# A change to a kernel

A Trainium2 kernel in raw Bass. Each change is traced through the code before it is run; then its result is given, and at the end why.

## The inputs

From the reference program:

~~~python
kernel_name = 'mk_gnn_resnorm_d2_gnn_r8_8c7efd'
~~~

The reference program's inputs, by name, type and shape:

~~~text
x: float32 [6250, 160]
src: int32 [200000]
dst: int32 [200000]
edge_attr_4: float32 [200000, 4]
edge_attr_8: float32 [200000, 8]
node_vec1: float32 [6250, 1]
L0_gnn_W_sc_s: float32 [64, 64]
L0_gnn_W_sc_v: float32 [32, 32]
L0_gnn_W1_s: float32 [64, 64]
L0_gnn_W1_v: float32 [32, 32]
L0_gnn_W2_s: float32 [96, 64]
L0_gnn_W2_v: float32 [96, 32]
L0_gnn_W3: float32 [96, 1]
L0_gnn_fcW1: float32 [8, 64]
L0_gnn_fcW2: float32 [64, 192]
L1_gnn_W1: float32 [64, 64]
L1_gnn_W2: float32 [32, 64]
L1_gnn_W3: float32 [64, 32]
L1_gnn_W4: float32 [32, 32]
L1_gnn_W5: float32 [32, 32]
L1_gnn_Ws: float32 [64, 64]
L1_gnn_Wv: float32 [32, 32]
~~~

## The kernel

This version passes the check below. Parts that the changes do not touch are left out, as marked.

~~~python
from contextlib import ExitStack
import numpy as np
import concourse.bass as bass
from concourse import mybir
ALU = mybir.AluOpType
ACT = mybir.ActivationFunctionType
F32 = mybir.dt.float32
I32 = mybir.dt.int32
BF16 = mybir.dt.bfloat16
AX = mybir.AxisListType
P = 128
NODES, EDGES = 6250, 200000
MUL0, MUL1 = 64, 32
D = MUL0 + 3 * MUL1
NY = 4
RAD, HID = 8, 64
WNUM = 2 * MUL0 + 2 * MUL1
CH = 7
CHUNK = CH * P
NCH = -(-EDGES // CHUNK)
RING = 4
assert NCH % RING == 0
TILES = NCH * CH
EPAD = TILES * P
WIN = P // NY
FRONT = (CH + 1) // 2
SPAN = FRONT * P
G = 7
NT = -(-NODES // P)
NG = NT // G
PAIRS = [(a, b) for b in range(3) for a in range(3)]
TERMS = len(PAIRS) - 1
K_HALF = TERMS * RAD
assert 2 * K_HALF <= P
STEP_EDGES = RING * CHUNK
SUB = RAD * STEP_EDGES // P
XT_RING = 3
assert NG * G == NT and NG % XT_RING == 1
DVE_SHARE = 4
LOOPS = NCH // RING
ROW = NY * D
BLOCKS = ROW // P
PIECE = 512
TOTAL_ROWS = (LOOPS - 1) * PIECE
BATCH = 5
EARLY, LATE = 2, (LOOPS - 1) // BATCH - 2
EARLY_NODES = EARLY * BATCH * PIECE // NY
assert TOTAL_ROWS >= (NODES + WIN) * NY
PROD = 2 * D
OUTS = (1 + D, D)
INV3, INV6 = 1 / np.sqrt(3.0), 1 / np.sqrt(6.0)
MIX = 1 / np.sqrt(MUL0 + MUL1)
C1 = np.sqrt(3.0 / (MUL0 + 2 * MUL1))
LIN_S, LIN_V = 1 / np.sqrt(MUL0), 1 / np.sqrt(MUL1)
NEIGHBORS = 10.0
EPS = 1e-5
TURN = 2 * np.pi
TURN_HI = 6.28125
TURN_MID = float(np.float32(TURN - TURN_HI))
TURN_LO = float(TURN - TURN_HI - TURN_MID)
ROUND = 1.5 * 2.0**23
PI_IN = 3.1415925
def split_in_three(nc, dve, value, rest, parts):
    nc.vector.tensor_copy(parts[:, 0, :], value)
    dve.drain()
    nc.vector.tensor_tensor(rest, value, parts[:, 0, :], ALU.subtract)
    dve.drain()
    nc.vector.tensor_copy(parts[:, 1, :], rest)
    dve.drain()
    nc.vector.tensor_tensor(rest, rest, parts[:, 1, :], ALU.subtract)
    dve.drain()
    return nc.vector.tensor_copy(parts[:, 2, :], rest)
def store_parts(eng, keep, i, b, parts, stored):
    eng.dma_start(keep["radial_parts"].rearrange("(l a p j) -> l p a j", a=3, p=P, j=SUB)[
        bass.ds(i * 3 + b, 1)].rearrange("l p a j -> (l p) a j"), parts).then_inc(stored, 16)
def load_and_embed(nc, io, keep):
    with ExitStack() as ctx:
        def sb(name, shape, dt=F32):
            return ctx.enter_context(nc.sbuf_tensor(name, shape, dt))
        def sem(name):
            return ctx.enter_context(nc.semaphore(name))
# ... lines 82 to 85 left out
        map0_scale = sb("map0_scale", [P, BLOCKS, 1])
        dst_int = sb("dst_int", [P, TILES], I32)
        dst_chunks = sb("dst_chunks", [NCH // 2, 2, CHUNK], I32)
        warm = sb("warm", [P, 1])
        raw = sb("first_raw", [P, 2 * SUB])
        rest = sb("first_rest", [P, 2 * SUB])
        parts = sb("first_parts", [P, 3, 2 * SUB], BF16)
        fc1_rows = sb("fc1_rows", [P, 2 * HID])
        fc1_masks = sb("fc1_masks", [P, 3])
        fc1_rest = sb("fc1_rest", [P, 2 * HID])
        fc1_parts = sb("fc1_parts", [P, 3, 2 * HID], BF16)
        range_rows = sb("range_rows", [NCH // 2, 2, 2], I32)
        least = sb("least", [P, 2, 2 * LOOPS])
        banks = ctx.enter_context(nc.psum_tensor("embed_banks", [P, G, 512], F32))
        embed_in = sem("embed_in")
        embed_scaled = sem("embed_scaled")
        weights_in = sem("weights_in")
        attr_in = sem("attr_in")
        xt_in = [sem(f"xt_in_slot{h}_") for h in range(XT_RING)]
        embedded = sem("embedded")
        rows_out = sem("rows_out")
        self_out = sem("self_out")
        rows_stored = sem("rows_stored")
        zeros_made = sem("zeros_made")
        chunks_in = sem("chunks_in")
        ranges_made = sem("ranges_made")
        ranges_stored = sem("ranges_stored")
        ranges_in = sem("ranges_in")
        dst_in = sem("dst_in")
        src_in = sem("src_in")
        y_front_in = sem("y_front_in")
        raw_in = sem("first_raw_in")
        split = sem("first_split")
        parts_stored = sem("first_parts_stored")
        block = ctx.enter_context(nc.Block())
        weights = (("map0", keep["map0"]), ("map0_scale", map0_scale), ("fc1_rows", fc1_rows), ("fc1_masks", fc1_masks), ("fc2", keep["fc2"]),
                   ("window_nodes", keep["window_nodes"]), ("identity", keep["identity"]),
                   ("harmonic_mask", keep["harmonic_mask"]))
        @block.sync
        def _(sp):
            def load_columns(g):
                h, cols = g % XT_RING, slice(g * (G * P), (g + 1) * (G * P))
                sp.dma_start(xt_a[:, h, :], io["x_t"][0:P, cols]).then_inc(xt_in[h], 16)
                sp.dma_start(xt_b[:, h, :], io["x_t"][P:D, cols]).then_inc(xt_in[h], 16)
            def clear(k):
                rows = keep["total0"][k * (BATCH * PIECE):(k + 1) * (BATCH * PIECE), :]
                sp.dma_start(rows.rearrange("(k p r) f -> p k (r f)", p=P, r=PIECE // P),
                             keep["zeros"][:].unsqueeze(1).broadcast_to([P, BATCH, PIECE // P * D])
                             ).then_inc(keep["early_zeros"], 16)
            sp.dma_start(embed_a[:], io["embed_a"]).then_inc(embed_in, 16)
            sp.dma_start(embed_b[:], io["embed_b"]).then_inc(embed_in, 16)
            load_columns(0)
            sp.dma_start(keep["attr"][:], io["attr"]).then_inc(attr_in, 16)
            load_columns(1)
            load_columns(2)
            for name, place in weights:
                sp.dma_start(place[:], io[name]).then_inc(weights_in, 16)
            for i in range(2):
                sp.dma_start(raw[:, i * SUB:(i + 1) * SUB], io["radial"][i]).then_inc(raw_in, 16)
            for g in range(XT_RING, NG):
                sp.wait_ge(embedded, (g - XT_RING + 1) * G)
                load_columns(g)
            sp.wait_ge(split, 1)
            for i in range(2):
                for b in range(3):
                    store_parts(sp, keep, i, b, parts[:, :, i * SUB:(i + 1) * SUB], parts_stored)
            sp.wait_ge(zeros_made, 1)
            clear(0)
            sp.wait_ge(rows_stored, 16 * NG)
            for k in range(1, EARLY):
                clear(k)
            sp.dma_start(keep["y"][:, TILES // 2:, :], io["y"][:, TILES // 2:, :]).then_inc(keep["y_in"], 16)
            sp.wait_ge(parts_stored, 32 * 3)
        @block.tensor
        def _(pe):
            pe.wait_ge(embed_scaled, 2)
            def embed_group(g, i, h):
                pe.wait_ge(xt_in[h], i * 32 + 32)
                for t in range(G):
                    pe.wait_ge(self_out, g * G + (t + 1))
                    out = banks[:, t, 0:2 * D].rearrange("p (a f) -> p a f", a=2)
                    cols = slice(t * P, t * P + P)
                    pe.matmul(out[:, :, 0:P], xt_a[:, h, cols], embed_a[:], start=True, stop=True)
                    pe.matmul(out[:, :, P:], xt_b[:, h, cols], embed_b[:], start=True, stop=True).then_inc(embedded, 1)
            with pe.Fori(0, NG // XT_RING) as i:
                for h in range(XT_RING):
                    embed_group(i * XT_RING + h, i, h)
            embed_group(NG - 1, NG // XT_RING, 0)
        @block.scalar
        def _(act):
            act.wait_ge(zeros_made, 1)
            nc.scalar.activation(warm[:], keep["zeros"][:, 0:1], ACT.Copy)
            act.wait_ge(attr_in, 16)
            with act.Fori(0, NG) as g:
                for t in range(G):
                    n = g * G + t
                    act.wait_ge(embedded, n + 1)
                    nc.scalar.activation(keep["rows"][:, bass.ds(n, 1), :].rearrange("p t f -> p (t f)"),
                                         banks[:, t, 0:D], ACT.Copy, scale=keep["attr"][:, bass.ds(n, 1)]
                                         ).then_inc(rows_out, 1)
                act.wait_ge(rows_out, g * G + G)
                act.dma_start(keep["src_table"].rearrange("(t p) f -> p t f", p=P)[:, bass.ds(g * G, G), :],
                              keep["rows"][:, bass.ds(g * G, G), :]).then_inc(rows_stored, 16)
            act.wait_ge(rows_stored, 16 * NG)
        @block.vector
        def _(dve):
            nc.vector.memset(keep["zeros"][:], 0.0).then_inc(zeros_made, 1)
            nc.vector.memset(least[:], float(NODES))
            dve.sem_inc(self_out, G)
            dve.wait_ge(embed_in, 32)
            nc.vector.tensor_scalar(embed_a[0:MUL0], embed_a[0:MUL0], float(LIN_S), None, ALU.mult)
            nc.vector.tensor_scalar(embed_a[MUL0:], embed_a[MUL0:], float(LIN_V), None,
                                    ALU.mult).then_inc(embed_scaled, 1)
            nc.vector.tensor_scalar(embed_b[:], embed_b[:], float(LIN_V), None, ALU.mult).then_inc(embed_scaled, 1)
            dve.wait_ge(chunks_in, 16)
            nc.vector.tensor_reduce(range_rows[:, :, 0], dst_chunks[:], AX.X, ALU.min)
            nc.vector.tensor_reduce(range_rows[:, :, 1], dst_chunks[:], AX.X, ALU.max).then_inc(ranges_made, 1)
            dve.wait_ge(attr_in, 16)
            def take_self(groups):
                with dve.Fori(*groups) as g:
                    for t in range(G):
                        n = g * G + t
                        dve.wait_ge(rows_out, n + 1)
                        nc.vector.tensor_scalar(keep["sc"][:, bass.ds(n, 1), :].rearrange("p t f -> p (t f)"),
                                                banks[:, t, D:2 * D], keep["attr"][:, bass.ds(n, 1)], None,
                                                ALU.mult).then_inc(self_out, 1)
            take_self((0, 2))
            dve.wait_ge(raw_in, 32)
# ... lines 214 to 217 left out
            dve.drain()
            nc.vector.tensor_reduce(least[:, 0, 0:LOOPS], keep["first_node"][:].rearrange("p (l r) -> p l r", r=RING),
                                    AX.X, ALU.min)
            reach, at = 1, 0
            while reach < LOOPS:
                dve.drain()
                nc.vector.tensor_tensor(least[:, 1 - at, 0:LOOPS], least[:, at, 0:LOOPS],
                                        least[:, at, reach:reach + LOOPS], ALU.min)
                reach, at = 2 * reach, 1 - at
            for first, then in ((1 / P, -(P - 1) / (2 * P)), (1.0, ROUND), (1.0, -ROUND)):
                dve.drain()
                nc.vector.tensor_scalar(least[:, at, 0:LOOPS], least[:, at, 0:LOOPS], first, then, ALU.mult, ALU.add)
            dve.drain()
            nc.vector.tensor_copy(keep["ready"][:], least[:, at, 0:LOOPS])
            take_self((3, 4))
            dve.wait_ge(dst_in, 16)
            nc.vector.tensor_copy(keep["dst"][:], dst_int[:])
            take_self((4, 5))
            dve.wait_ge(weights_in, 16 * len(weights))
            nc.vector.tensor_scalar(keep["fc2"][:], keep["fc2"][:], float(1 / np.sqrt(HID)), None, ALU.mult)
            split_in_three(nc, dve, fc1_rows[:], fc1_rest[:], fc1_parts)
            dve.drain()
            nc.vector.tensor_scalar(fc1_rows[:], fc1_parts[:, 0, :], fc1_masks[:, 0:1], None, ALU.mult)
            dve.drain()
            nc.vector.scalar_tensor_tensor(fc1_rows[:], fc1_parts[:, 1, :], fc1_masks[:, 1:2], fc1_rows[:],
                                           ALU.mult, ALU.add)
            dve.drain()
            nc.vector.scalar_tensor_tensor(keep["fc1"][:], fc1_parts[:, 2, :], fc1_masks[:, 2:3], fc1_rows[:],
                                           ALU.mult, ALU.add)
            nc.vector.tensor_tensor(keep["map0"][:], keep["map0"][:],
                                    map0_scale[:].broadcast_to([P, BLOCKS, OUTS[0]]), ALU.mult)
            dve.drain()
            nc.vector.tensor_scalar(keep["map0"][:, :, 0:1], keep["map0"][:, :, 0:1], 0.1, None, ALU.mult)
            take_self((5, NG))
        @block.gpsimd
        def _(pool):
            pool.dma_start(dst_chunks[:], io["dst_chunks"]).then_inc(chunks_in, 16)
            pool.dma_start(keep["src"][:], io["src"]).then_inc(src_in, 16)
            pool.dma_start(dst_int[:], io["dst"]).then_inc(dst_in, 16)
            pool.wait_ge(ranges_made, 1)
            pool.dma_start(keep["range_table"].rearrange("a (p q) -> (a p) q", q=4),
                           range_rows[:].rearrange("p a b -> p (a b)")).then_inc(ranges_stored, 16)
            pool.wait_ge(ranges_stored, 16)
            pool.dma_start(keep["ranges"][:], keep["range_table"].broadcast_to([P, 2 * NCH])).then_inc(ranges_in, 16)
            pool.wait_ge(embedded, 3 * G)
            pool.dma_start(keep["y"][:, 0:TILES // 2, :], io["y"][:, 0:TILES // 2, :]).then_inc(y_front_in, 16)
            pool.wait_ge(y_front_in, 16)
            pool.wait_ge(src_in, 16)
            pool.wait_ge(dst_in, 16)
            pool.wait_ge(ranges_in, 16)
def sum_over_edges(nc, io, keep, layer, result=None):
    weighted = layer == 0
# ... lines 270 to 272 left out
    with ExitStack() as ctx:
        def sb(name, shape, dt=F32):
            return ctx.enter_context(nc.sbuf_tensor(f"{name}{layer}", shape, dt))
        def sem(name):
            return ctx.enter_context(nc.semaphore(f"{name}{layer}"))
        def psum(name, shape):
            return ctx.enter_context(nc.psum_tensor(f"{name}{layer}", shape, F32))
# ... lines 280 to 347 left out
        block = ctx.enter_context(nc.Block())
        node_map = keep["map0"] if weighted else keep["map1"]
        outs = OUTS[layer]
        results = map_bank[:, P:P + outs]
        banks_of = [[0, 1], [4, 5], [6], [2, 3]]
        NB = len(banks_of)
        def node_counter(eng, name):
            counter = eng.alloc_register(f"{name}{layer}")
            eng.reg_mov(counter, 0)
            return counter
        def tile_of(eng, counter):
            return eng.snap(counter, min_val=0, max_val=NT - 1)
        def if_ready(eng, i, counter, work):
            ready = eng.value_load(keep["ready"][0:1, bass.ds(i, 1)])
            tile = tile_of(eng, counter)
            with eng.If(ready > tile):
                work(tile)
                eng.reg_add(counter, counter, 1)
        def if_begun(eng, begun, counter, work):
            first, tile = eng.snap(begun), tile_of(eng, counter)
            with eng.If(first > tile):
                work(tile)
                eng.reg_add(counter, counter, 1)
        def if_group(eng, counted, counter, work):
            tiles, group = eng.snap(counted), eng.snap(counter, min_val=0, max_val=NG - 1)
            with eng.If(tiles >= group * G + G):
                work(group)
                eng.reg_add(counter, counter, 1)
        def over_rest(eng, counter, *works):
            with eng.Fori(tile_of(eng, counter), NT) as tile:
                for work in works:
                    work(tile)
        def over_chunks(eng, step):
            with eng.Fori(0, NCH // RING - 1) as i:
                for h in range(RING):
                    step(i * RING + h, i, h)
            for h in range(RING):
                step(NCH - RING + h, NCH // RING - 1, h)
        def is_last(c, ahead):
            return isinstance(c, int) and c + ahead >= NCH
        def lap(i, h, ring):
            return i * (RING // ring) + (h // ring + 1)
        def bounds(eng, c, addressed=False):
            known = dict(min_val=0, max_val=NODES - 1) if addressed else {}
            lo = eng.value_load(keep["ranges"][0:1, bass.ds(c * 2, 1)], **known)
            hi = eng.value_load(keep["ranges"][0:1, bass.ds(c * 2 + 1, 1)], **known)
            return lo, hi
        def stage_indices(copy, c, h):
            copy(indices[:, h, :], keep["src"][:, bass.ds(c * CH, CH)]).then_inc(indices_ready, 1)
        @block.gpsimd
        def _(pool):
            def gather(c, h):
                pool.wait_ge(indices_ready, c + 1)
                pool.sem_inc(gathers_begun, 1)
                for k in range(CH):
                    pool.indirect_dma_start(
                        gathered[:, h, k, :], None, table,
                        bass.IndirectOffsetOnAxis(indices[:, h, k:k + 1], axis=0),
                    ).then_inc(rows_in[h], 16)
            for c in range(RING):
                gather(c, c)
            def gather_ahead(c, i, h):
                if is_last(c, RING):
                    return
                if weighted:
                    pool.wait_ge(w_used, (c + 1) * NB)
                else:
                    pool.wait_ge(chunk_summed, c + 1)
                gather(c + RING, h)
            over_chunks(pool, gather_ahead)
        @block.sync
        def _(sp):
            passes = sp.alloc_register(f"sp_passes{layer}")
            sp.reg_mov(passes, 0)
            if weighted:
                sp.wait_ge(keep["early_zeros"], 16 * EARLY)
            sp.dma_start(slab[:], total[0:P, :]).then_inc(slab_stored, 16)
            begun = node_counter(sp, "sp_begun")
            def load_node(tile):
                n = sp.snap(passes)
                sp.wait_ge(slab_stored, n * 16 + 16)
                sp.sem_inc(totals_complete, 1)
                sp.wait_ge(transposed, tile + 1)
                sp.dma_start(sums[:], total[0:NT * P * NY, :].rearrange("(t p d) f -> t p (d f)", p=P, d=NY)[
                    bass.ds(tile, 1)].rearrange("t p f -> p (t f)")).then_inc(sums_in, 16)
            def add_windows(c, early=False):
                lo, hi = bounds(sp, c, addressed=True)
                if early:
                    with sp.If(hi >= EARLY_NODES - WIN):
                        sp.wait_ge(zeros_in_loop, 16 * BATCH * LATE)
                        sp.sem_inc(late_rows_seen, 1)
                with sp.Fori(lo, hi + 1, WIN) as base:
                    n = sp.snap(passes)
                    rows = total[bass.ds(base * NY, P), :]
                    sp.wait_ge(slab_stored, n * 16 + 16)
                    sp.dma_start(slab[:], rows).then_inc(slab_in, 16)
                    sp.wait_ge(window_added, n + 2)
                    sp.dma_start(rows, slab[:]).then_inc(slab_stored, 16)
                    sp.reg_add(passes, passes, 1)
            def loop_step(i, early=False):
                if_ready(sp, i, begun, load_node)
                for h in range(RING):
                    add_windows(i * RING + h, early)
            if weighted:
                with sp.Fori(0, LATE) as i:
                    loop_step(i, early=True)
                sp.wait_ge(zeros_in_loop, 16 * BATCH * LATE)
            with sp.Fori(LATE if weighted else 0, LOOPS) as i:
                loop_step(i)
            over_rest(sp, begun, load_node)
            n = sp.snap(passes)
            sp.wait_ge(slab_stored, n * 16 + 16)
            sp.sem_inc(all_stored, 1)
        @block.tensor
        def _(pe):
            def make_hidden(c, i, h):
                pe.wait_ge(radial_in[h % 2], lap(i, h, 2) * 16)
                if not (isinstance(c, int) and c == 0):
                    pe.wait_ge(hid_active, c)
                pe.matmul(hid_bank[:, 0:SPAN], keep["fc1"][:], radial[:, h % 2, :],
                          start=True, stop=True).then_inc(hid_ready, 1)
# ... lines 469 to 486 left out
            def sum_window(h, n, made, count):
                pe.wait_ge(window_added, n + 1)
                pe.wait_ge(made, count + 1)
                for k in range(CH):
                    mm = pe.matmul(window[:, 0:width], spread[:, h % 2, k, :],
                                   product[:, h % 2, k, :] if weighted else gathered[:, h, k, :],
                                   start=(k == 0), stop=(k == CH - 1))
                mm.then_inc(window_ready, 1)
                pe.reg_add(passes, passes, 1)
            def sum_windows(c, i, h):
                if not weighted:
                    pe.wait_ge(rows_in[h], lap(i, h, RING) * (16 * CH))
                sum_window(h, pe.snap(passes), spread_ready, c)
                lo, hi = bounds(pe, c)
                with pe.If(hi - lo >= WIN):
                    with pe.Fori(lo + WIN, hi + 1, WIN):
                        sum_window(h, pe.snap(passes), more_spread, pe.snap(extra))
                        pe.reg_add(extra, extra, 1)
            def turn_node(tile):
                pe.wait_ge(sums_in, tile * 16 + 16)
                pe.wait_ge(results_out, tile + 1)
                for k in range(BLOCKS):
                    out = turn_bank[:, k * P:(k + 1) * P] if k < BLOCKS - 1 else map_bank[:, 0:P]
                    mm = pe.transpose(out, sums[:, k * P:(k + 1) * P], keep["identity"][:])
                mm.then_inc(transposed, 1)
            def map_node(tile):
                pe.wait_ge(turned_out, tile + 1)
                for k in range(BLOCKS):
                    mm = pe.matmul(results, turned[:, k * P:(k + 1) * P], node_map[:, k, :],
                                   start=(k == 0), stop=(k == BLOCKS - 1))
                mm.then_inc(mapped, 1)
# ... lines 518 to 523 left out
            def step(c, i, h):
                if weighted and not is_last(c, 1):
                    make_weights(c + 1)
                if weighted and not is_last(c, 2):
                    make_hidden(c + 2, i, h + 2)
                sum_windows(c, i, h)
                if h == 1:
                    if_ready(pe, i, begun, turn_node)
                if h == 2:
                    if_begun(pe, begun, done, map_node)
# ... lines 534 to 536 left out
        def _(act):
            def turn_out(tile):
                act.wait_ge(transposed, tile + 2)
                nc.scalar.copy(turned[:, 0:512], turn_bank[:])
                nc.scalar.copy(turned[:, 512:], map_bank[:, 0:P]).then_inc(turned_out, 1)
            def take_results(tile):
                act.wait_ge(mapped, tile + 1)
                if weighted:
                    nc.scalar.copy(keep["rows"][:, bass.ds(tile, 1), :].rearrange("p t f -> p (t f)"), results[:, 1:])
                    nc.scalar.copy(keep["angle"][:, bass.ds(tile, 1)], results[:, 0:1]).then_inc(results_out, 1)
                else:
                    act.wait_ge(relus_used, tile + 1)
                    nc.scalar.activation(relus[:], results, ACT.Relu).then_inc(results_out, 1)
# ... lines 550 to 553 left out
                def close_node(tile):
                    act.wait_ge(var_ready, tile + 1)
                    nc.scalar.activation(norm[:, 1:2], norm[:, 0:1], ACT.Sqrt).then_inc(std_ready, 1)
                    act.wait_ge(normed, tile + 1)
                    act.dma_start(result.rearrange("(t p) f -> p t f", p=P)[:, bass.ds(tile, 1), :],
                                  keep["rows"][:, bass.ds(tile, 1), :]).then_inc(result_stored, 16)
# ... lines 560 to 575 left out
            def load_radial(i, h):
                i, h = i + h // RING, h % RING
                if h == 0 and not isinstance(i, int):
                    act.wait_ge(parts_stored, i * 48)
                at = i * (len(PAIRS) * RAD * STEP_EDGES) + h * CHUNK
                rows = keep["radial_parts"][bass.ds(at, K_HALF * STEP_EDGES)].rearrange("(k e) -> k e", e=STEP_EDGES)
                act.dma_start(radial[:, h % 2, :],
                              rows[:, 0:2 * SPAN].rearrange("k (b e) -> b k e", b=2)).then_inc(radial_in[h % 2], 16)
            load_radial(0, 0)
            load_radial(0, 1)
            def activate(c, i, h):
                if not (isinstance(c, int) and c == 0):
                    act.wait_ge(w_ready, c * NB)
                act.wait_ge(hid_ready, c + 1)
                nc.scalar.activation(hidden[:], hid_bank[:, 0:SPAN], ACT.Silu,
                                     scale=float(1 / np.sqrt(RAD))).then_inc(hid_active, 1)
                if not is_last(c, 2):
                    load_radial(i, h + 2)
            def clear(table, at):
                return act.dma_start(table[bass.ds(at, PIECE), :].rearrange("(p r) f -> p (r f)", p=P),
                                     keep["zeros"][:])
            def loop_step(i, late=False, group=None):
                if group is not None:
                    act.dma_start(keep["x"][:, bass.ds(group * G, G), :],
                                  io["x"][:, bass.ds(group * G, G), :]).then_inc(x_in, 16)
                act.dma_start(raw[:], io["radial"].rearrange("l p j -> p l j")[:, bass.ds(i + 2, 1), :].rearrange(
                    "p l j -> p (l j)")).then_inc(raw_in, 16)
                for h in range(1, RING + 1):
                    activate(i * RING + h, i, h)
                    if h == 1:
                        if_group(act, begun, sined, take_sines)
                    if h == 2:
                        clear(keep["total1"], i * PIECE).then_inc(next_zeros, 16)
                    if late:
                        for k in (0, 1) if h == 1 else (h,):
                            clear(total, (i * BATCH + (EARLY * BATCH + k)) * PIECE).then_inc(zeros_in_loop, 16)
                    if h == 2:
                        act.wait_ge(split, i + 1)
                    if h >= 2:
                        store_parts(act, keep, i + 2, h - 2, parts[:], parts_stored)
                    if h == 3:
                        if_ready(act, i, begun, turn_out)
                    if h == 4:
                        if_begun(act, begun, done, take_results)
            sined = node_counter(act, "act_sined")
            def take_sines(group):
                act.wait_ge(angles_ready, group + 1)
                nc.scalar.activation(sines[:], angles[:], ACT.Sin).then_inc(sines_ready, 1)
            activate(0, 0, 0)
            with act.Fori(0, NG) as i:
                loop_step(i, late=True, group=i)
            with act.Fori(NG, LATE) as i:
                loop_step(i, late=True)
            with act.Fori(LATE, LOOPS - 1) as i:
                loop_step(i)
            act.wait_ge(parts_stored, 48 * LOOPS)
            for h in range(1, RING):
                activate(NCH - RING + h, LOOPS - 1, h)
                if h == 1:
                    if_group(act, begun, sined, take_sines)
            if_ready(act, LOOPS - 1, begun, turn_out)
            if_begun(act, begun, done, take_results)
            over_rest(act, begun, turn_out, take_results)
            with act.Fori(act.snap(sined, min_val=0, max_val=NG - 1), NG) as group:
                take_sines(group)
            act.wait_ge(next_zeros, 16 * (LOOPS - 1))
        @block.vector
        def _(dve):
            passes = dve.alloc_register(f"dve_passes{layer}")
            dve.reg_mov(passes, 0)
            def weigh(c, i, h):
                slot, half = h % RING, h % 2
                dve.wait_ge(rows_in[slot], lap(i, h, RING) * (16 * CH))
                if not is_last(c, RING):
                    stage_indices(nc.vector.tensor_copy, c + RING, slot)
                for b, tiles in enumerate(banks_of):
                    m, pair = len(tiles), slice(tiles[0], tiles[-1] + 1)
                    dve.wait_ge(w_ready, c * NB + b + 1)
                    w = w_banks[:, b, 0:m * WNUM].rearrange("p (t w) -> p t w", t=m)
                    nc.vector.tensor_tensor(
                        product[:, half, pair, :].rearrange("p t (a f) -> p t a f", a=2)[:, :, :, 0:MUL0],
                        w[:, :, 0:2 * MUL0].rearrange("p t (a f) -> p t a f", a=2),
                        gathered[:, slot, pair, 0:MUL0].unsqueeze(2).broadcast_to([P, m, 2, MUL0]), ALU.mult)
                    for j, k in enumerate(tiles):
                        last = nc.vector.tensor_tensor(
                            product[:, half, k, :].rearrange("p (a f) -> p a f", a=2)[:, :, MUL0:D].rearrange(
                                "p a (c u) -> p a c u", c=3),
                            w[:, j, 2 * MUL0:].rearrange("p (a u) -> p a u", a=2).unsqueeze(2).broadcast_to(
                                [P, 2, 3, MUL1]),
                            gathered[:, slot, k, MUL0:D].rearrange("p (c u) -> p c u", c=3).unsqueeze(1).broadcast_to(
                                [P, 2, 3, MUL1]), ALU.mult)
                    last.then_inc(w_used, 1)
            def make_spread(c, h, first, made):
                nc.vector.scalar_tensor_tensor(
                    chosen[:, h % 2, :, :], keep["dst"][:, bass.ds(c * CH, CH)].unsqueeze(2).broadcast_to([P, CH, WIN]), first,
                    keep["window_nodes"][:].unsqueeze(1).broadcast_to([P, CH, WIN]), ALU.subtract, ALU.is_equal)
                dve.drain()
                nc.vector.tensor_tensor(
                    spread[:, h % 2, :, :].rearrange("p k (n d) -> p k n d", d=NY),
                    chosen[:, h % 2, :, :].unsqueeze(3).broadcast_to([P, CH, WIN, NY]),
                    keep["y"][:, bass.ds(c * CH, CH), :].unsqueeze(2).broadcast_to([P, CH, WIN, NY]),
                    ALU.mult).then_inc(made, 1)
            def first_spread(c, h):
                make_spread(c, h, keep["first_node"][:, bass.ds(c, 1)], spread_ready)
            def add_window(n):
                dve.wait_ge(slab_in, n * 16 + 16)
                dve.wait_ge(window_ready, n + 1)
                if not weighted:
                    nc.vector.tensor_tensor(slab[:], window[:, 0:D], slab[:], ALU.add).then_inc(window_added, 1)
                else:
                    nc.vector.scalar_tensor_tensor(slab[:], window[:, 0:D], keep["harmonic_mask"][:, 0:1],
                                                   slab[:], ALU.mult, ALU.add)
                    dve.drain()
                    nc.vector.scalar_tensor_tensor(slab[:], window[:, D:PROD], keep["harmonic_mask"][:, 1:2],
                                                   slab[:], ALU.mult, ALU.add).then_inc(window_added, 1)
                dve.reg_add(passes, passes, 1)
            def sum_windows(c, h):
# ... lines 693 to 713 left out
            def normalise_node(tile):
                row = keep["rows"][:, bass.ds(tile, 1), :].rearrange("p t f -> p (t f)")
                dve.wait_ge(results_out, tile + 2)
                nc.vector.scalar_tensor_tensor(row, row, 2.0, relus[:], ALU.mult, ALU.add).then_inc(relus_used, 1)
                dve.drain()
                nc.vector.bn_stats(stats6[:], row)
                dve.drain()
                nc.vector.bn_aggr(moments[:], stats6[:])
                dve.drain()
                nc.vector.tensor_scalar(norm[:, 0:1], moments[:, 1:2], EPS, None, ALU.add).then_inc(var_ready, 1)
                dve.wait_ge(std_ready, tile + 1)
                nc.vector.reciprocal(norm[:, 2:3], norm[:, 1:2])
                dve.drain()
                nc.vector.scalar_tensor_tensor(norm[:, 3:4], moments[:, 0:1], -1.0, norm[:, 2:3], ALU.mult, ALU.mult)
                dve.drain()
                nc.vector.tensor_scalar(row, row, norm[:, 2:3], norm[:, 3:4], ALU.mult, ALU.add).then_inc(normed, 1)
            def make_angles(group):
                dve.wait_ge(results_out, group * G + (G + 1))
                vv, at = nc.vector, bass.ds(group * G, G)
                vv.tensor_tensor(ang[:], keep["angle"][:, at], keep["attr"][:, at], ALU.mult)
                dve.drain()
                vv.tensor_scalar(turns[:], ang[:], float(1 / TURN), ROUND, ALU.mult, ALU.add)
                dve.drain()
                vv.tensor_scalar(turns[:], turns[:], -ROUND, None, ALU.add)
                for part in (TURN_HI, TURN_MID, TURN_LO):
                    dve.drain()
                    vv.scalar_tensor_tensor(ang[:], turns[:], -part, ang[:], ALU.mult, ALU.add)
                dve.drain()
                vv.tensor_scalar(below[:], ang[:], float(np.pi / 2), float(-TURN), ALU.is_gt, ALU.mult)
                vv.tensor_scalar(angles[:, 1, :], ang[:], float(np.pi / 2), None, ALU.add)
                vv.tensor_scalar(angles[:, 0, :], ang[:], PI_IN, -PI_IN, ALU.min, ALU.max)
                dve.drain()
                vv.tensor_tensor(angles[:, 1, :], angles[:, 1, :], below[:], ALU.add)
                dve.drain()
                vv.tensor_scalar(angles[:, 1, :], angles[:, 1, :], PI_IN, -PI_IN, ALU.min,
                                 ALU.max).then_inc(angles_ready, 1)
            def add_rows(group):
                vv, at = nc.vector, bass.ds(group * G, G)
                dve.wait_ge(sines_ready, group + 1)
                vv.tensor_tensor(sine_attr[:], sines[:, 0, :], keep["attr"][:, at], ALU.mult)
                dve.drain()
                dve.wait_ge(x_in, 16 * NG)
                def row(place, t):
                    return place[:, bass.ds(group * G + t, 1), :].rearrange("p t f -> p (t f)")
                for part, factor, more in ((keep["rows"], sine_attr[:, :], keep["x"]),
                                           (keep["sc"], sines[:, 1, :], keep["rows"])):
                    for t in range(G):
                        vv.scalar_tensor_tensor(row(keep["rows"], t), row(part, t), factor[:, t:t + 1],
                                                row(more, t), ALU.mult, ALU.add)
                    dve.drain()
                for t in range(G):
                    vv.bn_stats(group_stats6[:, t, :], row(keep["rows"], t))
                dve.drain()
                for t in range(G):
                    vv.bn_aggr(group_stats[:, t, :], group_stats6[:, t, :])
                dve.drain()
                vv.tensor_copy(keep["stats"][:, at, :], group_stats[:])
            def step(c, i, h):
                if weighted and h == 0:
                    if_group(dve, counted, angled, make_angles)
                if weighted and h == 1:
                    if_ready(dve, i, counted, lambda tile: None)
                if weighted and h == 2:
                    with dve.If(dve.snap(angled) > dve.snap(added)):
                        add_rows(dve.snap(added, min_val=0, max_val=NG - 1))
                        dve.reg_add(added, added, 1)
                if not is_last(c, 1):
                    if weighted:
                        weigh(c + 1, i, h + 1)
                    first_spread(c + 1, h + 1)
                sum_windows(c, h)
                if weighted and h == 0 and not is_last(c, RING):
                    dve.wait_ge(raw_in, i * 16 + 16)
                    dve.wait_ge(parts_stored, i * 48 + 48)
                    split_in_three(nc, dve, raw[:], rest[:], parts).then_inc(split, 1)
                if not weighted and h == 3:
                    if_ready(dve, i, begun, normalise_node)
            if weighted:
                counted, angled, added = (node_counter(dve, f"dve_{name}") for name in ("counted", "angled", "added"))
            else:
                begun = node_counter(dve, "dve_begun")
                dve.sem_inc(relus_used, 1)
            over_chunks(dve, step)
            if weighted:
                with dve.Fori(dve.snap(angled, min_val=0, max_val=NG - 1), NG) as group:
                    make_angles(group)
                    add_rows(group)
            else:
                over_rest(dve, begun, normalise_node)
def close_layer_0(nc, io, keep):
    with ExitStack() as ctx:
        def sb(name, shape, dt=F32):
            return ctx.enter_context(nc.sbuf_tensor(name, shape, dt))
        def sem(name):
            return ctx.enter_context(nc.semaphore(name))
        norm = sb("row_norm", [P, 4, NT])
        mid_s = sb("mid_s", [MUL0, ROW])
        mid_v = sb("mid_v", [MUL1, 3, ROW])
        end_s = sb("end_s", [MUL0, MUL0])
        end_v = sb("end_v", [MUL1, MUL1])
        map1_scale = sb("map1_scale", [P, BLOCKS, 4])
        mix_banks = ctx.enter_context(nc.psum_tensor("mix_banks", [P, 2, 512], F32))
# ... lines 816 to 824 left out
        def row(place, n):
            return place[:, bass.ds(n, 1), :].rearrange("p t f -> p (t f)")
        @block.sync
        def _(sp):
            for place, name in ((mid_s, "mid_s"), (mid_v, "mid_v"), (end_s, "end_s"), (end_v, "end_v"),
                                (map1_scale, "map1_scale")):
                sp.dma_start(place[:], io[name]).then_inc(mids_in, 16)
            with sp.Fori(0, NG) as g:
                sp.wait_ge(normed_dve, g + 1)
                sp.wait_ge(normed_act, g + 1)
                sp.dma_start(keep["x1_table"].rearrange("(t p) f -> p t f", p=P)[:, bass.ds(g * G, G), :],
                             keep["rows"][:, bass.ds(g * G, G), :]).then_inc(x1_stored, 16)
            sp.wait_ge(x1_stored, 16 * NG)
        @block.tensor
        def _(pe):
            pe.wait_ge(mids_in, 16 * 5)
            for k in range(BLOCKS):
                cols = slice(k * P, (k + 1) * P)
                pe.matmul(mix_banks[:, 0, k * MUL0:(k + 1) * MUL0], mid_s[:, cols], end_s[:], start=True, stop=True)
                for c in range(3):
                    at = (k * 3 + c) * MUL1
                    mm = pe.matmul(mix_banks[:, 1, at:at + MUL1], mid_v[:, c, cols], end_v[:], start=True, stop=True)
            mm.then_inc(mixed, 1)
        @block.scalar
        def _(act):
            act.wait_ge(var_ready, 1)
            nc.scalar.activation(norm[:, 1, :], norm[:, 0, :], ACT.Sqrt).then_inc(std_ready, 1)
            act.wait_ge(shift_ready, 1)
            with act.Fori(0, NG) as g:
                for t in range(DVE_SHARE, G):
                    n = g * G + t
                    ins = nc.scalar.activation(row(keep["rows"], n), row(keep["rows"], n), ACT.Identity,
                                               bias=norm[:, 3, bass.ds(n, 1)], scale=norm[:, 2, bass.ds(n, 1)])
                ins.then_inc(normed_act, 1)
        @block.vector
        def _(dve):
            vv = nc.vector
            vv.tensor_scalar(norm[:, 0, :], keep["stats"][:, :, 1], EPS, None, ALU.add).then_inc(var_ready, 1)
            dve.wait_ge(std_ready, 1)
            vv.reciprocal(norm[:, 2, :], norm[:, 1, :])
            dve.drain()
            vv.scalar_tensor_tensor(norm[:, 3, :], keep["stats"][:, :, 0], -1.0, norm[:, 2, :],
                                    ALU.mult, ALU.mult).then_inc(shift_ready, 1)
            dve.drain()
            with dve.Fori(0, NG) as g:
                for t in range(DVE_SHARE):
                    n = g * G + t
                    ins = vv.tensor_scalar(row(keep["rows"], n), row(keep["rows"], n), norm[:, 2, bass.ds(n, 1)],
                                           norm[:, 3, bass.ds(n, 1)], ALU.mult, ALU.add)
                ins.then_inc(normed_dve, 1)
            dve.wait_ge(mixed, 1)
            vv.tensor_tensor(keep["map1"][:, :, 0:MUL0],
                             mix_banks[:, 0, 0:BLOCKS * MUL0].rearrange("p (k f) -> p k f", k=BLOCKS),
                             map1_scale[:, :, 0:1].broadcast_to([P, BLOCKS, MUL0]), ALU.mult)
            vv.tensor_tensor(keep["map1"][:, :, MUL0:].rearrange("p k (c u) -> p k c u", c=3),
                             mix_banks[:, 1, 0:BLOCKS * 3 * MUL1].rearrange("p (k c u) -> p k c u", k=BLOCKS, c=3),
                             map1_scale[:, :, 1:].unsqueeze(3).broadcast_to([P, BLOCKS, 3, MUL1]), ALU.mult)
def build(nc, io, out):
    with ExitStack() as ctx:
        def sb(name, shape, dt=F32):
            return ctx.enter_context(nc.sbuf_tensor(name, shape, dt))
        keep = {
            "rows": sb("rows", [P, NT, D]),
            "sc": sb("self_rows", [P, NT, D]),
            "x": sb("x_rows", [P, NT, D]),
            "angle": sb("angle", [P, NT]),
            "stats": sb("row_stats", [P, NT, 2]),
            "attr": sb("node_attr", [P, NT]),
            "src": sb("edge_src", [P, TILES + CH], I32),
            "dst": sb("edge_dst", [P, TILES]),
            "y": sb("edge_y", [P, TILES, NY]),
            "ranges": sb("ranges", [P, 2 * NCH], I32),
            "first_node": sb("first_node", [P, NCH]),
            "ready": sb("ready", [P, LOOPS], I32),
            "fc1": sb("fc1", [2 * K_HALF, 2 * HID], BF16),
            "fc2": sb("fc2", [2 * HID, WNUM]),
            "map0": sb("map0", [P, BLOCKS, OUTS[0]]),
            "map1": sb("map1", [P, BLOCKS, OUTS[1]]),
            "window_nodes": sb("window_nodes", [P, WIN]),
            "identity": sb("identity", [P, P]),
            "harmonic_mask": sb("harmonic_mask", [P, 2]),
            "zeros": sb("zeros", [P, PIECE // P * D]),
            "y_in": ctx.enter_context(nc.semaphore("y_in")),
            "early_zeros": ctx.enter_context(nc.semaphore("early_zeros")),
            "radial_parts": nc.dram_tensor("radial_parts", ((LOOPS + 1) * len(PAIRS) * P * SUB,), BF16,
                                           kind="Internal").ap(),
            "src_table": nc.dram_tensor("src_table", (NT * P, D), F32, kind="Internal").ap(),
            "x1_table": nc.dram_tensor("x1_table", (NT * P, D), F32, kind="Internal").ap(),
            "total0": nc.dram_tensor("total0", (TOTAL_ROWS, D), F32, kind="Internal").ap(),
            "total1": nc.dram_tensor("total1", (TOTAL_ROWS, D), F32, kind="Internal").ap(),
            "range_table": nc.dram_tensor("range_table", (1, 2 * NCH), I32, kind="Internal").ap(),
# ... lines 916 to 920 left out
def kernel(**inputs):
    import numpy as np
    import concourse.bacc as bacc
    from concourse.bass_utils import run_bass_kernel_spmd
    f = {name: np.asarray(a) for name, a in inputs.items()}
    def by_node(a):
        full = np.zeros((NT * P, a.shape[1]), a.dtype)
        full[:NODES] = a
        return np.ascontiguousarray(full.reshape(NT, P, -1).transpose(1, 0, 2))
    def by_edge(a, fill=0):
        full = np.full((EPAD, a.shape[1]), fill, a.dtype)
        full[:EDGES] = a
        return full
    def in_tiles(a):
        return np.ascontiguousarray(a.reshape(TILES, P, -1).transpose(1, 0, 2))
    def by_component(a):
        v = a[:, MUL0:].reshape(len(a), MUL1, 3).transpose(0, 2, 1)
        return np.concatenate([a[:, :MUL0], v.reshape(len(a), 3 * MUL1)], axis=1)
    def scalars(d):
        return slice(d * D, d * D + MUL0)
    def vectors(d, c):
        at = d * D + MUL0 + c * MUL1
        return slice(at, at + MUL1)
    def in_blocks(a):
        return np.ascontiguousarray(a.reshape(BLOCKS, P, -1).transpose(1, 0, 2))
# ... lines 946 to 978 left out
    for half in range(2):
        fc1_rows[half, :, half] = np.tile(f["L0_gnn_fcW1"], (TERMS, 1))
    for t in range(TERMS):
        fc1_masks[:, t, :, PAIRS[t][1]] = 1.0
    radial = np.zeros((LOOPS + 1, P, SUB), x.dtype)
    radial[:LOOPS] = by_edge(f["edge_attr_8"]).T.reshape(RAD, LOOPS, P // RAD, SUB).transpose(1, 0, 2, 3).reshape(
        LOOPS, P, SUB)
    dst = by_edge(f["dst"].astype(np.int32)[:, None], f["dst"][-1])
    arrays = {
        "x": by_node(x),
        "x_t": x_t,
        "attr": by_node(f["node_vec1"])[:, :, 0].copy(),
        "src": np.pad(in_tiles(by_edge(f["src"].astype(np.int32)[:, None]))[:, :, 0], ((0, 0), (0, CH))),
        "dst": in_tiles(dst)[:, :, 0].copy(),
        "dst_chunks": dst.reshape(NCH // 2, 2, CHUNK),
        "y": in_tiles(by_edge(y)),
# ... lines 995 to 997 left out
        "fc1_rows": fc1_rows.reshape(P, 2 * HID),
        "fc1_masks": fc1_masks.reshape(P, 3),
        "fc2": np.concatenate([f["L0_gnn_fcW2"]] * 2),
        "map0": in_blocks(map0),
        "map0_scale": in_blocks(map0_scale),
        "map1_scale": in_blocks(map1_scale),
        "mid_s": mid_s,
        "mid_v": mid_v,
        "end_s": np.ascontiguousarray(f["L1_gnn_Ws"]),
        "end_v": np.ascontiguousarray(f["L1_gnn_Wv"]),
        "window_nodes": np.broadcast_to(np.arange(WIN, dtype=np.float32), (P, WIN)).copy(),
        "identity": np.eye(P, dtype=np.float32),
        "harmonic_mask": np.stack([np.arange(P) % NY == 0, np.arange(P) % NY != 0], axis=1).astype(np.float32),
    }
    nc = bacc.Bacc("TRN2", target_bir_lowering=False, num_devices=1)
    io = {name: nc.dram_tensor(f"in_{name}", a.shape, mybir.dt.from_np(a.dtype), kind="ExternalInput").ap()
          for name, a in arrays.items()}
    out = nc.dram_tensor("out_rows", (NT * P, D), F32, kind="ExternalOutput").ap()
    build(nc, io, out)
    run = run_bass_kernel_spmd(nc, [{f"in_{name}": a for name, a in arrays.items()}], core_ids=[0])
    rows = run.results[0]["out_rows"][:NODES]
    v = rows[:, MUL0:].reshape(NODES, 3, MUL1).transpose(0, 2, 1)
    return np.concatenate([rows[:, :MUL0], v.reshape(NODES, 3 * MUL1)], axis=1)
~~~

## The check

Each version is built for the chip and then run in the instruction-level simulator with its race detector on. The run must end, and the outputs must be finite and agree with the reference within bounds. A version can fail by a data race, a semaphore race, a deadlock, NaN or inf, wrong values, a read of memory that it has not written, or a refusal by the build. The simulator fills memory that was never written with NaN and refuses most reads of bytes that still belong to an earlier tile.

## Change 1, to the kernel above

~~~diff
--- before.py
+++ after.py
@@ -96,6 +96,8 @@
         fc1_parts = sb("fc1_parts", [P, 3, 2 * HID], BF16)
         range_rows = sb("range_rows", [NCH // 2, 2, 2], I32)
         least = sb("least", [P, 2, 2 * LOOPS])
+        begun = sb("begun", [P, 2, 2 * LOOPS])
+        steps = sb("steps", [P, LOOPS])
         banks = ctx.enter_context(nc.psum_tensor("embed_banks", [P, G, 512], F32))
         embed_in = sem("embed_in")
         embed_scaled = sem("embed_scaled")
@@ -120,7 +122,7 @@
         block = ctx.enter_context(nc.Block())
         weights = (("map0", keep["map0"]), ("map0_scale", map0_scale), ("fc1_rows", fc1_rows), ("fc1_masks", fc1_masks), ("fc2", keep["fc2"]),
                    ("window_nodes", keep["window_nodes"]), ("identity", keep["identity"]),
-                   ("harmonic_mask", keep["harmonic_mask"]))
+                   ("harmonic_mask", keep["harmonic_mask"]), ("steps", steps))
         @block.sync
         def _(sp):
             def load_columns(g):
@@ -191,6 +193,8 @@
         def _(dve):
             nc.vector.memset(keep["zeros"][:], 0.0).then_inc(zeros_made, 1)
             nc.vector.memset(least[:], float(NODES))
+            nc.vector.memset(begun[:], float(NODES))
+            nc.vector.memset(keep["groups"][:], 0)
             dve.sem_inc(self_out, G)
             dve.wait_ge(embed_in, 32)
             nc.vector.tensor_scalar(embed_a[0:MUL0], embed_a[0:MUL0], float(LIN_S), None, ALU.mult)
@@ -229,11 +233,27 @@
                 nc.vector.tensor_scalar(least[:, at, 0:LOOPS], least[:, at, 0:LOOPS], first, then, ALU.mult, ALU.add)
             dve.drain()
             nc.vector.tensor_copy(keep["ready"][:], least[:, at, 0:LOOPS])
+            dve.wait_ge(weights_in, 16 * len(weights))
+            nc.vector.tensor_tensor(begun[:, 0, LOOPS:], least[:, at, 0:LOOPS], steps[:], ALU.subtract)
+            reach, at = 1, 0
+            while reach < LOOPS:
+                dve.drain()
+                nc.vector.tensor_tensor(begun[:, 1 - at, LOOPS:], begun[:, at, LOOPS:],
+                                        begun[:, at, LOOPS - reach:2 * LOOPS - reach], ALU.min)
+                reach, at = 2 * reach, 1 - at
+            dve.drain()
+            nc.vector.tensor_tensor(begun[:, at, LOOPS:], begun[:, at, LOOPS:], steps[:], ALU.add)
+            dve.drain()
+            nc.vector.scalar_tensor_tensor(begun[:, at, LOOPS:], steps[:], 1.0, begun[:, at, LOOPS:], ALU.add, ALU.min)
+            for first, then in ((1 / G, -(G - 1) / (2 * G)), (1.0, ROUND), (1.0, -ROUND)):
+                dve.drain()
+                nc.vector.tensor_scalar(begun[:, at, LOOPS:], begun[:, at, LOOPS:], first, then, ALU.mult, ALU.add)
+            dve.drain()
+            nc.vector.tensor_copy(keep["groups"][:, 1:], begun[:, at, LOOPS:])
             take_self((3, 4))
             dve.wait_ge(dst_in, 16)
             nc.vector.tensor_copy(keep["dst"][:], dst_int[:])
             take_self((4, 5))
-            dve.wait_ge(weights_in, 16 * len(weights))
             nc.vector.tensor_scalar(keep["fc2"][:], keep["fc2"][:], float(1 / np.sqrt(HID)), None, ALU.mult)
             split_in_three(nc, dve, fc1_rows[:], fc1_rest[:], fc1_parts)
             dve.drain()
@@ -368,9 +388,10 @@
             with eng.If(first > tile):
                 work(tile)
                 eng.reg_add(counter, counter, 1)
-        def if_group(eng, counted, counter, work):
-            tiles, group = eng.snap(counted), eng.snap(counter, min_val=0, max_val=NG - 1)
-            with eng.If(tiles >= group * G + G):
+        def if_group(eng, i, counter, work):
+            groups = eng.value_load(keep["groups"][0:1, bass.ds(i, 1)])
+            group = eng.snap(counter, min_val=0, max_val=NG - 1)
+            with eng.If(groups > group):
                 work(group)
                 eng.reg_add(counter, counter, 1)
         def over_rest(eng, counter, *works):
@@ -603,7 +624,7 @@
                 for h in range(1, RING + 1):
                     activate(i * RING + h, i, h)
                     if h == 1:
-                        if_group(act, begun, sined, take_sines)
+                        if_group(act, i, sined, take_sines)
                     if h == 2:
                         clear(keep["total1"], i * PIECE).then_inc(next_zeros, 16)
                     if late:
@@ -632,7 +653,7 @@
             for h in range(1, RING):
                 activate(NCH - RING + h, LOOPS - 1, h)
                 if h == 1:
-                    if_group(act, begun, sined, take_sines)
+                    if_group(act, LOOPS - 1, sined, take_sines)
             if_ready(act, LOOPS - 1, begun, turn_out)
             if_begun(act, begun, done, take_results)
             over_rest(act, begun, turn_out, take_results)
@@ -768,15 +789,12 @@
                     vv.bn_aggr(group_stats[:, t, :], group_stats6[:, t, :])
                 dve.drain()
                 vv.tensor_copy(keep["stats"][:, at, :], group_stats[:])
+            def add_group(group):
+                make_angles(group)
+                add_rows(group)
             def step(c, i, h):
-                if weighted and h == 0:
-                    if_group(dve, counted, angled, make_angles)
-                if weighted and h == 1:
-                    if_ready(dve, i, counted, lambda tile: None)
                 if weighted and h == 2:
-                    with dve.If(dve.snap(angled) > dve.snap(added)):
-                        add_rows(dve.snap(added, min_val=0, max_val=NG - 1))
-                        dve.reg_add(added, added, 1)
+                    if_group(dve, i, added, add_group)
                 if not is_last(c, 1):
                     if weighted:
                         weigh(c + 1, i, h + 1)
@@ -789,15 +807,14 @@
                 if not weighted and h == 3:
                     if_ready(dve, i, begun, normalise_node)
             if weighted:
-                counted, angled, added = (node_counter(dve, f"dve_{name}") for name in ("counted", "angled", "added"))
+                added = node_counter(dve, "dve_added")
             else:
                 begun = node_counter(dve, "dve_begun")
                 dve.sem_inc(relus_used, 1)
             over_chunks(dve, step)
             if weighted:
-                with dve.Fori(dve.snap(angled, min_val=0, max_val=NG - 1), NG) as group:
-                    make_angles(group)
-                    add_rows(group)
+                with dve.Fori(dve.snap(added, min_val=0, max_val=NG - 1), NG) as group:
+                    add_group(group)
             else:
                 over_rest(dve, begun, normalise_node)
 def close_layer_0(nc, io, keep):
@@ -896,6 +913,7 @@
             "ranges": sb("ranges", [P, 2 * NCH], I32),
             "first_node": sb("first_node", [P, NCH]),
             "ready": sb("ready", [P, LOOPS], I32),
+            "groups": sb("groups", [P, LOOPS + 1], I32),
             "fc1": sb("fc1", [2 * K_HALF, 2 * HID], BF16),
             "fc2": sb("fc2", [2 * HID, WNUM]),
             "map0": sb("map0", [P, BLOCKS, OUTS[0]]),
@@ -1007,6 +1025,7 @@
         "end_v": np.ascontiguousarray(f["L1_gnn_Wv"]),
         "window_nodes": np.broadcast_to(np.arange(WIN, dtype=np.float32), (P, WIN)).copy(),
         "identity": np.eye(P, dtype=np.float32),
+        "steps": np.broadcast_to(np.arange(LOOPS, dtype=np.float32), (P, LOOPS)).copy(),
         "harmonic_mask": np.stack([np.arange(P) % NY == 0, np.arange(P) % NY != 0], axis=1).astype(np.float32),
     }
     nc = bacc.Bacc("TRN2", target_bir_lowering=False, num_devices=1)
~~~

### Trace

1. The hunks, in order.
 - load_and_embed gains `begun` [128, 2, 112] and `steps` [128, 56], both fp32 in SBUF.
 - `weights` gains ("steps", steps), so the tuple grows from 8 to 9 loads on `weights_in`.
 - VectorE gets two memsets, `begun` to 6250 and `keep["groups"]` to 0.
 - The `weights_in` wait moves ahead of take_self((3, 4)). A new prefix-min computation fills `keep["groups"][:, 1:]`.
 - `if_group` takes `i` and loads `groups[i]` instead of comparing a tile counter.
 - Both ScalarE calls of `if_group` pass `i` or `LOOPS - 1`.
 - VectorE: make_angles at h == 0 and the counting at h == 1 go. At h == 2, `add_group` runs make_angles and add_rows together.
 - The counters `counted` and `angled` go, and the tail loop starts from `added`.
 - `keep["groups"]` is [128, 57] int32. The host array "steps" is arange(56), repeated per partition.

2. Constants: NCH = 224, RING = 4, LOOPS = 56, NT = 49, G = 7, NG = 7, LATE = 9, NB = 4. The additions take 896 + 224 + 228 bytes per partition, which is small growth.

3. Who writes `steps` before its first read? SP issues `sp.dma_start(place[:], io[name]).then_inc(weights_in, 16)` nine times, and `arrays` holds "steps" as (128, 56) float32. VectorE waits for 16 * 9 = 144 before `begun[:, 0, LOOPS:]` is formed. The Trainium skill's DMA page says that only the full increment means that the data has landed, and 144 is the full count of all nine. SP issues these loads after load_columns(2) and before any wait, so the earlier wait makes no cycle. The later readers of fc2, fc1_rows and map0 still follow the wait.

4. Is the prefix min right? The counter obeys b(i+1) = b(i) + 1 if ready[i] > b(i). With nondecreasing `ready` this is min(b(i) + 1, ready[i]), hence min(i + 1, min over j ≤ i of ready[j] - j + i). The code subtracts `steps`, takes minima at reach 1, 2, 4, 8, 16, 32, adds `steps`, and takes the min with steps + 1. At reach 32 the source slice is 24:80, whose first 32 columns are pads holding 6250 in both planes. Each pass has a drain in front. Values match.

5. Is the division by 7 right? For x = 7k + r, x/7 - 3/7 lies within 3/7 of k, and adding and subtracting ROUND gives k. The copy to int32 follows a drain. Column 0 of `groups` holds the memset's 0, and columns 1 to 56 come from the copy, with many drained operations after the memset. groups[i] is thus floor(b(i)/7), and the largest index, 55, is inside 57 columns.

6. Does ScalarE decide as before? At loop i, h == 1 it used `begun` before that loop's if_ready at h == 3, which is b(i). The test `groups > group` equals b(i) >= 7 * group + 7. The decision on ScalarE is unchanged, and so is its place. VectorE reads the same groups[i] with `added`, so both engines choose the same loop i for each group.

7. The removed block at h == 0 held make_angles, with its wait on `results_out` and its increment of `angles_ready`. Who still waits on that increment, and where? `take_sines` has `act.wait_ge(angles_ready, group + 1)`. ScalarE runs it in loop i just after activate(4i + 1) and before activate(4i + 2). VectorE now makes the increment only at the start of step c = 4i + 2. What must VectorE finish between?

8. First groups by hand. Sorted destinations, as the window ranges suggest, give about 111.6 nodes per loop. So ready[9] is about floor(1004/128) = 7 and b(10) = 7. For loops 0 to 9 groups[i] is 0 and neither branch runs. At about loop 10, groups[10] = 1 > 0, and both engines enter the branch in this loop. The exact number depends on the inputs, but b must pass 7 well before loop 55, where ready is about 47.

9. Loop 10 with chunks 40 to 43. ScalarE runs activate(41), bringing `hid_active` to 42 (chunks 0 to 41). Then take_sines(0) waits for angles_ready >= 1. ScalarE's queue is strictly in order, so activate(42) cannot run before that wait is met.

10. TensorE, step c = 41 (h = 1): make_weights(42), then make_hidden(43). The latter has `pe.wait_ge(hid_active, c)` with c = 43. The count is 42 while activate(42) has not run, so TensorE stops here at the latest. The body of make_weights is left out. If it waits for the hidden values of chunk 42, it stops sooner, but the printed wait is enough. TensorE's own sum_windows(41) comes after make_hidden(43) and so never issues.

11. VectorE: step c = 40 runs weigh(41), first_spread(41) and sum_windows(40). Those need make_weights(41) and TensorE's step 40, whose make_hidden(42) wants hid_active >= 42, which is met. Step c = 41 then runs weigh(42), waiting for w_ready >= 42 * 4 + b + 1, weights whose source `hidden` for chunk 42 is written only by activate(42). Even were those weights issued, sum_windows(41) needs TensorE's window for chunk 41, and `add_window` waits for `window_ready`. TensorE is stopped ahead of that window. VectorE's sum_windows is partly left out, but chunk 41's window has no other source. VectorE does not get to step 42, where `if_group(dve, i, added, add_group)` would increment `angles_ready`.

12. Can another increment satisfy angles_ready? The only `then_inc(angles_ready, 1)` is the last line of make_angles, which is called only from add_group, at h == 2 or in the tail. Neither is reachable. The ring is closed: ScalarE waits for VectorE's angles, VectorE for chunk 42's weights or chunk 41's window, and TensorE for ScalarE's activation of chunk 42. Formerly make_angles ran at the start of step 40, which needed none of these, so the same ScalarE wait was met.

13. Remaining places. In the final part ScalarE calls if_group at h == 1 in loop 55 in the same position, with the same hazard. The tail on VectorE does angles and then rows, while ScalarE's tail takes sines per group, which pairs correctly but is not reached. The int32 memset and copies are legal SBUF operations for VectorE.

14. Weighing: the arithmetic of `groups` and its loads hold. The moved make_angles closes a three-engine wait cycle the first time a group becomes ready inside the layer-0 loop, on every schedule. Nothing earlier fails. The forecast is that layer 0 stops around loop 10 with ScalarE on `angles_ready`.

Verdict before the run: it deadlocks (chance of passing: 3 in 100).

### Result

The version deadlocked.

~~~text
DeadlockException: Deadlock detected!
simulate(): machine quiescent with 9 timeline(s) still parked — deadlock:
  Core 0: PE waits for ACT, ACT waits for DVE, DVE waits for PE.
  The program has branches, so an instruction said to be still to come may never run.
  Core 0: PE is stuck at I-6838 (FusedRegOps, just before kernel.py:500): hid_active0 (Sem133) is 38 and must be >= 39. ACT I-2811 (Activation, kernel.py:611) adds 1 on each pass of its loop, and ACT is stuck in that loop at I-2830; 6 more instructions would add to it.
  Core 0: ACT is stuck at I-2830 (Activation, kernel.py:644): angles_ready0 (Sem159) is 0 and must be >= 1. DVE I-3405 (TensorScalarPtr, kernel.py:769) would add 1, but comes 73 instructions after I-3264, where DVE is stuck; 2 more instructions would add to it.
  Core 0: DVE is stuck at I-3264 (TensorTensor, kernel.py:676): w_ready0 (Sem134) is 152 and must be >= 153. PE I-1649 (Matmult, kernel.py:500) adds 1 on each pass of its loop, and PE is stuck in that loop at I-6838; 27 more instructions would add to it.
  Core 0: SP is stuck at I-1451 (DMACopy, kernel.py:466): window_added0 (Sem140) is 38 and must be >= 39. DVE I-3173 (TensorScalarPtr, kernel.py:710) adds 1 on each pass of its loop, and DVE is stuck in that loop at I-3264; 15 more i
~~~

## Trying a fix

Steps 9 to 12 found it, one loop late: hid_active0 at 38 puts ScalarE after activate(37), loop 9. TensorE wants 39 and VectorE w_ready0 153, both for chunk 38. VectorE's add_group must move ahead of that demand, to h == 0.

~~~diff
--- before.py
+++ after.py
@@ -794,5 +794,5 @@
                 add_rows(group)
             def step(c, i, h):
-                if weighted and h == 2:
+                if weighted and h == 0:
                     if_group(dve, i, added, add_group)
                 if not is_last(c, 1):
~~~

At step 4i VectorE has already consumed the weights of chunk 4i and the window of chunk 4i - 1, so both waits of activate(4i + 1) are met and take_sines can answer. The new risk is VectorE holding at sines_ready within that step; ScalarE needs only earlier VectorE work before it. Loop 55 follows the same order. A fault hidden later, in the tail or the values, remains possible but unlikely. Chance of passing: 91 in 100.

The patched version passed the check.

The pass confirms that `add_group` at h == 0 opens the ring; the patched version was not run on a chip. It cures the fault and keeps the merged group work, giving up only its h == 2 place.

"must move" is too strong: by the printed lines, h == 1 also comes ahead of that demand, and both `take_sines` calls could likely instead follow ScalarE's activation at h == 2. "needs only earlier VectorE work" omits earlier TensorE work and DMAs. The argument for the patch also rests on left-out lines, among them the bodies of `make_weights` and of VectorE's `sum_windows`.

## Why change 1 failed

The rule comes from the code: ScalarE issues `take_sines` in loop i between activate(4i + 1) and activate(4i + 2), so the angles must come before VectorE needs anything made from the second. `make_angles` at h == 0 had ensured that.

A chip would hang too: the Trainium skill makes the ScalarE and VectorE queues strict FIFO, and VectorE reaches each increment of `angles_ready` only after the wait where it is stuck.

The trace in hindsight. The verdict was right. Steps 7 to 12 decided it, by asking what VectorE must finish before the moved increment.

Step 8 is false in "For loops 0 to 9 groups[i] is 0": the result puts the stop in loop 9, so groups[9] is 1. Its "both engines enter the branch in this loop" is false too: ScalarE enters in loop 9, and VectorE never reaches its branch there. The step's rate of 111.6 nodes per loop is slightly low, because it spreads the 6250 nodes over the padded loops; at loop 8 it gives 893 nodes and only 6 tiles. There are 200000/6250 = 32 edges per node on average, so a loop of 3584 edges covers about 112 nodes. Loop 8 begins at edge 28672, about node 896, which is right at 7 tiles, and the result settles that b(9) = 7. The "around loop 10" of step 14 is one loop late, and the chunk numbers in steps 9 to 12 shift down by four.

Step 10 left make_weights open. The result settles that TensorE stops before a matmul that adds to `w_ready`, sooner than the printed wait in make_hidden. Step 11 rests on left-out lines too, since the call of `add_window` in VectorE's `sum_windows` is not printed; the result settles the ring through `w_ready`.

To carry over. When a producer's signal is moved later in a pipelined loop, find where the consumer's in-order queue waits for it, and check that nothing the producer must finish before the signal depends, even through a third engine, on what the consumer issues after that wait, prefetched chunks included.
